# A change to a kernel

A Trainium2 kernel in raw Bass. Each change is traced through the code before it is run; then its result is given, and at the end why.

## The inputs

The reference program's inputs, by name, type and shape:

~~~text
L0_attn_hidden_states: float32 [16, 256, 128]
L0_attn_Wq: float32 [128, 128]
L0_attn_Wk: float32 [128, 128]
L0_attn_Wv: float32 [128, 128]
L0_attn_Wg: float32 [128, 128]
L0_attn_Wo: float32 [128, 128]
L0_attn_sk_w1: float32 [128, 16]
L0_attn_sk_w2: float32 [16, 256]
L0_attn_sk_b2: float32 [256]
L0_attn_sv_w1: float32 [128, 16]
L0_attn_sv_w2: float32 [16, 256]
L0_attn_sv_b2: float32 [256]
L0_attn_gnorm_w: float32 [32]
L0_ffn_router_ln_w: float32 [128]
L0_ffn_router_ln_b: float32 [128]
L0_ffn_router_w: float32 [128, 8]
L0_ffn_router_b: float32 [8]
L0_ffn_exp_ln_w: float32 [8, 128]
L0_ffn_exp_ln_b: float32 [8, 128]
L0_ffn_w1: float32 [8, 128, 512]
L0_ffn_b1: float32 [8, 512]
L0_ffn_w2: float32 [8, 512, 128]
L0_ffn_b2: float32 [8, 128]
L0_ffn_out_ln_w: float32 [128]
L0_ffn_out_ln_b: float32 [128]
L0_c: float32 [16, 128]
L0_wmod: float32 [128, 768]
~~~

## The kernel

This version passes the check below. Parts that the changes do not touch are left out, as marked.

~~~python
import numpy as np
from contextlib import ExitStack
import concourse.bass as bass
from concourse import mybir
F32 = mybir.dt.float32
BF16 = mybir.dt.bfloat16
U32 = mybir.dt.uint32
ACT = mybir.ActivationFunctionType
ALU = mybir.AluOpType
AX = mybir.AxisListType
P = 128
NB = 16
T = 256
D = 128
H = 4
HD = D // H
M = 64
# ... lines 18 to 33 left out
STEPS = 12
NS = -(-(NC2 + NE - 1) // STEPS) * STEPS
NROUND = NS // STEPS
GROUPS = [(b, b + 1) for b in range(0, NB - 2, 2)] + [(NB - 2,), (NB - 1,)]
def build(nc, inp, out):
    with ExitStack() as ctx:
        def sb(name, shape, dt=F32):
            return ctx.enter_context(nc.sbuf_tensor(name, shape, dt))
# ... lines 42 to 48 stand in the diff
        low1 = sb("low1", [P, 2 * LOW])
        low2 = sb("low2", [P, 4, P])
        cosT, sinT = sb("cosT", [P, T]), sb("sinT", [P, T])
        ident = sb("ident", [P, P])
        headmean = sb("headmean", [P, P])
# ... lines 54 to 84 left out
        ctx = ExitStack()
# ... lines 86 to 93 left out
        iota_j = sb("iota_j", [1, NS])
        mv1 = sb("mv1", [P, 2, 2]); st1 = sb("st1", [P, 2, 6]); ve1 = sb("ve1", [P, 2]); rs1 = sb("rs1", [P, 2])
        mv2 = sb("mv2", [P, 2, 2]); st2 = sb("st2", [P, 2, 6]); ve2 = sb("ve2", [P, 2]); rs2 = sb("rs2", [P, 2])
        mv3 = sb("mv3", [P, 2, 2]); st3 = sb("st3", [P, 2, 6]); ve3 = sb("ve3", [P, 2]); rs3 = sb("rs3", [P, 2])
# ... lines 98 to 106 stand in the diff
        g_sb, eg = sb("g_sb", [P, 2, T]), sb("eg", [P, 2, T])
        gate = sb("gate", [P, 4, T])
        wkT = sb("wkT", [P, 2, 2, T])
        wvT = sb("wvT", [P, 4, 2, T])
        z = sb("z", [P, 2, 4, T])
        r0 = sb("r0", [P, 4, T])
        rz = sb("rz", [P, 2, 4, T])
        wk_tok = sb("wk_tok", [P, 2, 2, H * M])
        S_sb = sb("S_sb", [P, 3, 512])
        A_sb = sb("A_sb", [P, 3, 512])
        eps_col = sb("eps_col", [P, 1])[:]
# ... lines 118 to 130 stand in the diff
            xhat_rdy ropemul_rdy lg2_rdy  lgsub_rdy t1_rdy on_rdy  rsum_rdy clip_rdy z_rdy
            set_route pad_fill pad_st endrow_rdy bt_rdy wb_st oh_rdy rank_mm slot_rdy xs_st tot_mm table_rdy
            rstd1_rdy gate_rdy wob_rdy rstd2_rdy s_masked rope_rdy rstd3_rdy a_masked egc_rdy pnorm_rdy dve_chain""".split()
        S = {n: sem(n) for n in names}
        def need(eng, name, batch):
            if isinstance(batch, int) and not 0 <= batch < NB:
                return
            eng.wait_ge(S[name], batch + 1)
        def need_apart(eng, name, batch):
            eng.wait_ge(S["vec_tp"], 1)
            need(eng, name, batch)
        def live(batch):
            return not isinstance(batch, int) or 0 <= batch < NB
# ... lines 144 to 146 left out
        def group_ending(batch):
            for g, group in enumerate(GROUPS):
# ... lines 149 to 151 left out
        SENT = {b: group[-1] + 5 + (n if group[-1] < NB - 3 else 0) for group in GROUPS for n, b in enumerate(group)}
        def columns(g):
            return 4 * len(GROUPS[g])
        def group_tiles(g):
            return slice(2 * GROUPS[g][0], 2 * GROUPS[g][-1] + 2)
# ... lines 157 to 165 left out
        block = ctx.enter_context(nc.Block())
        @block.sync
        def _(sp):
            xv = inp["x"].rearrange("b (c p) d -> p (b c) d", p=P)
            sp.dma_start(x_sb[:, 0:4, :], xv[:, 0:4, :]).then_inc(S["ld_x0"], 16)
            sp.wait_ge(S["ld_c"], 16)
            for dst, name in ((Wq, "Wq"), (Wk, "Wk")):
                sp.dma_start(dst[:], inp[name]).then_inc(S["ld_qk"], 16)
            for dst, name in ((Wqr, "Wq"), (Wkr, "Wk")):
                dv = dst[:].rearrange("p (h two c) -> p h two c", h=H, two=2)
                sv = inp[name].rearrange("p (h two c) -> p h two c", h=H, two=2)
                for half in range(2):
                    sp.dma_start(dv[:, :, half, :], sv[:, :, 1 - half, :]).then_inc(S["ld_qk"], 16)
            for dst, name in ((Wv, "Wv"), (Wg, "Wg"), (Wo, "Wo"), (cosT, "cosT"), (sinT, "sinT"), (routw, "router_w")):
                sp.dma_start(dst[:], inp[name]).then_inc(S["ld_w"], 16)
            sp.dma_start(low1[:, 0:LOW], inp["sk_w1"]).then_inc(S["ld_w"], 16)
            sp.dma_start(low1[:, LOW:2 * LOW], inp["sv_w1"]).then_inc(S["ld_w"], 16)
            sp.dma_start(rbias[:], inp["router_b"].partition_broadcast(P)).then_inc(S["ld_w"], 16)
            sp.dma_start(x_sb[:, 4:NT, :], xv[:, 4:NT, :]).then_inc(S["ld_x"], 16)
            sp.dma_start(bt_sb[:, :, B2 - FF:B2 - FF + D], inp["b2"].rearrange("e d -> (e d)").partition_broadcast(P).rearrange("p (e d) -> p e d", e=NE)).then_inc(S["ld_b2"], 16)
            sp.dma_start(w2s[:], inp["w2"].rearrange("e (c p) d -> p e c d", p=P)).then_inc(S["ld_ffn"], 16)
            sp.wait_ge(S["mod_rdy"], 2)
            sp.dma_start(mod_dram, mod_rows[:]).then_inc(S["mod_st"], 16)
            sp.wait_ge(S["mod_st"], 16)
            sp.wait_ge(S["ld_b2"], 16)
# ... lines 191 to 213 left out
        def _(pool):
            def gate_step(a, k):
                need(pool, "sig_rdy", a)
                nc.gpsimd.tensor_tensor(gate[:, k, :], g_sb[:, k % 2, :], eg[:, k % 2, :], ALU.mult).then_inc(S["gate_rdy"], 1)
# ... lines 218 to 234 stand in the diff
            nc.gpsimd.memset(ones_b[:], 1.0)
            nc.gpsimd.memset(keep[:], 1.0).then_inc(S["set_route"], 1)
            pool.wait_ge(S["set_route"], 1)
            nc.gpsimd.iota(padrow[:, :, D], pattern=[[2 * P, 2 * NE]], base=SPARE, channel_multiplier=2, **small)
            nc.gpsimd.memset(padrow[:, :, D + 1], -1.0)
            nc.gpsimd.affine_select(out=upper[:], in_=upper[:], compare_op=ALU.is_ge, fill=0.0, base=0,
                                    pattern=[[-1, P]], channel_multiplier=1)
            nc.gpsimd.memset(keep[:, :, 0], 0.0)
            nc.gpsimd.iota(iota_e[:], pattern=[[1, NE]], base=0, channel_multiplier=0, **small)
            nc.gpsimd.iota(bt_sb[:, :, EXPERT - FF], pattern=[[1, NE]], base=0, channel_multiplier=0, **small)
            nc.gpsimd.iota(iota_j[:], pattern=[[1, NS]], base=0, channel_multiplier=0, **small)
            nc.gpsimd.iota(ebase[:], pattern=[[REGION, NE]], base=1 - P, channel_multiplier=0, **small)
            nc.gpsimd.memset(onehot[:, 0, :, 0], 0.0)
            nc.gpsimd.iota(region_base[:], pattern=[[REGION // P, NE], [0, CMAX]], base=0, channel_multiplier=0, **small)
            nc.gpsimd.iota(xrow[:, :, D], pattern=[[2, NT]], base=0, channel_multiplier=NC2, **small).then_inc(S["set_route"], 1)
# ... lines 250 to 259 left out
            def iteration(i, k):
                a, b, c, e, d = i, i - 1, i - 2, i - 3, i - 4
                kb, kc, ke, kd = (k - 1) % 4, (k - 2) % 4, (k - 3) % 4, (k - 4) % 4
# ... lines 263 to 265 left out
                if live(b):
                    gate_step(b, kb)
                if live(c):
                    pool.wait_ge(S[f"modb_ld{kc}"], slot_loads(c, kc))
                    if isinstance(c, int) and c == 0:
                        pool.wait_ge(S["vec_rdy"], 2)
                    need(pool, "out_mm", c - 2)
# ... lines 273 to 282 stand in the diff
                    nc.gpsimd.tensor_tensor(rs2[:], ve2[:], halves[:], ALU.pow).then_inc(S["rstd2_rdy"], 1)
# ... lines 284 to 294 stand in the diff
                if live(e):
                    need(pool, "ve3_rdy", e)
# ... lines 297 to 306 stand in the diff
                        v = lgs[:, kb % 2, tile, :].rearrange("p (h m) -> p h m", h=H)
# ... lines 308 to 320 stand in the diff
        @block.scalar
        def _(act):
            act.wait_ge(S["set_zero"], 1)
            rows = ((R_C, NB, "c"), (R_LNW, NE, "exp_ln_w"), (R_LNB, NE, "exp_ln_b"), (R_B1, NE * NC, "b1"), (R_RW, 1, "router_ln_w"), (R_RB, 1, "router_ln_b"))
            for r, n, name in rows:
# ... lines 326 to 328 left out
                act.dma_start(vec_rows[r:r + n, :], src).then_inc(S["ld_c" if name == "c" else "ld_rows"], 16)
            act.dma_start(vec_rows[R_GN:R_GN + 1, :].rearrange("o (h c) -> o h c", h=H),
                          inp["gnorm_w"].unsqueeze(0).unsqueeze(1).broadcast_to([1, H, HD])).then_inc(S["ld_rows"], 16)
            act.dma_start(wmod[:], inp["wmod"]).then_inc(S["ld_wmod"], 16)
            nc.scalar.preload_act_table_set("natural_log_exp_and_others")
            act.wait_ge(S["vec_rdy"], 1)
            nc.scalar.activation(cT[:, 1, :], cT[:, 0, :], ACT.Exp, scale=-1.0).then_inc(S["silu_e"], 1)
            for n, w2, bias in ((0, "sk_w2", "sk_b2"), (1, "sv_w2", "sv_b2")):
                act.dma_start(low2[n * LOW:(n + 1) * LOW, 2 * n:2 * n + 2, :],
                              inp[w2].rearrange("r (a c) -> r a c", a=2)).then_inc(S["low2_ld"], 16)
                act.dma_start(low2[2 * LOW:2 * LOW + 1, 2 * n:2 * n + 2, :],
                              inp[bias].unsqueeze(0).rearrange("o (a c) -> o a c", a=2)).then_inc(S["low2_ld"], 16)
            def iteration(i, k):
                a, b, c, e, d = i, i - 1, i - 2, i - 3, i - 4
                kb, kc, kd = (k - 1) % 4, (k - 2) % 4, (k - 4) % 4
                if live(b):
                    need(act, "wkT_tp", b)
                    need(act, "lg_mm", b - 2)
                    nc.scalar.copy(wk_tok[:, kb % 2, :, :], b3[:].rearrange("p (c n) -> p c n", c=2)).then_inc(S["wk_tok_rdy"], 1)
                if live(e):
                    need(act, "ms_mm", e)
                    need(act, "t1_rdy", e - 1)
                    nc.scalar.activation(rs[:], b6[:, 0:T], ACT.Ln, bias=eps_col).then_inc(S["rsln_rdy"], 1)
                    need(act, "rsln_rdy", e)
                    nc.scalar.activation(rs[:], rs[:], ACT.Exp, scale=-0.5).then_inc(S["rs_rdy"], 1)
                if live(b):
                    need(act, "z_rdy", b)
                    need(act, "rz_rdy", b - 1)
                    nc.scalar.activation(r0[:], z[:, kb % 2, :, :], ACT.Ln).then_inc(S["lnz_rdy"], 1)
# ... lines 358 to 360 left out
                if live(a):
                    if isinstance(a, int) and a == 0:
                        act.wait_ge(S["mod_rdy"], 1)
                    need(act, "xT_tp", a)
                    need(act, "glt_mm", a - 2)
                    nc.scalar.activation(hT[:, k % 2, :], b3[:, 0:T], ACT.Identity, bias=saT[:, bass.ds(a, 1)],
                                         scale=caT[:, bass.ds(a, 1)]).then_inc(S["hT_rdy"], 1)
                if live(d):
# ... lines 369 to 380 stand in the diff
                    nc.scalar.copy(v_tok[:, k, :, :], b3[:, 0:T].rearrange("p (c n) -> p c n", c=2)).then_inc(S["v_rdy"], 1)
                if live(d):
                    need(act, "rlog_mm", d)
                    nc.scalar.copy(rlog[:, bass.ds(d * 2, 2), :], b3[:, T:T + 2 * NE].rearrange("p (c n) -> p c n", c=2)).then_inc(S["rlog_rdy"], 1)
                if live(a):
                    need(act, "glt_mm", a)
                    need(act, "skv_mm", a - 2)
                    nc.scalar.copy(lT[0:2 * LOW, k % 2, :], b3[0:2 * LOW, T:2 * T]).then_inc(S["lT_rdy"], 1)
                if live(a):
                    need(act, "gate_rdy", a - 2)
# ... lines 391 to 403 stand in the diff
                if live(a):
                    need(act, "skv_mm", a)
                    need(act, "a_mm", a - 4)
                    nc.scalar.activation(wkT[:, k % 2, :, :], b4[:].rearrange("p (c n) -> p c n", c=2), ACT.Exp).then_inc(S["wkexp_rdy"], 1)
                    nc.scalar.activation(wvT[:, k, :, :], b5[:].rearrange("p (c n) -> p c n", c=2), ACT.Exp).then_inc(S["wexp_rdy"], 1)
                if live(c):
                    need(act, "oT_mm", c)
                    need(act, "ms_mm", c - 1)
# ... lines 412 to 424 left out
        def _(dve):
# ... lines 426 to 432 left out
                ins.then_inc(S["dve_chain"], 1)
                return chain[0]
            link(nc.vector.memset(vec_rows[:], 0.0))
            nc.vector.memset(low2[:], 0.0).then_inc(S["set_zero"], 1)
# ... lines 437 to 444 stand in the diff
            link(nc.vector.tensor_copy(vecT[:, 0:NROW], b3[:, 0:NROW]))
            nc.vector.tensor_copy(cT[:, 0, :], vecT[:, R_C:R_C + NB]).then_inc(S["vec_rdy"], 1)
            dve.wait_ge(S["silu_e"], 1)
            link(nc.vector.tensor_scalar(cT[:, 1, :], cT[:, 1, :], 1.0, None, ALU.add))
            link(nc.vector.reciprocal(cT[:, 2, :], cT[:, 1, :]))
            nc.vector.tensor_tensor(cT[:, 3, :], cT[:, 0, :], cT[:, 2, :], ALU.mult).then_inc(S["silu_rdy"], 1)
            dve.wait_ge(S["mod_mm"], 1)
            nc.vector.tensor_copy(saT[:], b3[:, 0:NB])
            nc.vector.tensor_scalar(caT[:], b3[:, NB:2 * NB], 1.0, None, ALU.add).then_inc(S["mod_rdy"], 1)
            def modulation_rows():
                for n, m in ((0, GA), (1, GB)):
                    g = b7[0:NB, m * D:(m + 1) * D]
                    link(nc.vector.tensor_copy(mod_tmp[:, n, 0, :], g))
                    link(nc.vector.scalar_tensor_tensor(out=mod_tmp[:, n, 1, :], in0=mod_tmp[:, n, 0, :], scalar=-1.0,
                                                        in1=mod_tmp[:, n, 0, :], op0=ALU.mult, op1=ALU.max))
                    nc.vector.tensor_scalar(mod_tmp[:, n, 1, :], mod_tmp[:, n, 1, :], 0.25, None, ALU.max)
                    link(nc.vector.tensor_scalar(mod_tmp[:, n, 0, :], mod_tmp[:, n, 0, :], 0.0, 2.0, ALU.is_ge, ALU.mult))
                    nc.vector.scalar_tensor_tensor(out=mod_rows[:, m * D:(m + 1) * D], in0=mod_tmp[:, n, 0, :], scalar=-1.0,
                                                   in1=mod_tmp[:, n, 1, :], op0=ALU.add, op1=ALU.mult)
                nc.vector.tensor_copy(mod_rows[:, SB_ * D:(SB_ + 1) * D], b7[0:NB, SB_ * D:(SB_ + 1) * D])
                nc.vector.tensor_scalar(mod_rows[:, CB * D:(CB + 1) * D], b7[0:NB, CB * D:(CB + 1) * D], 1.0, None,
                                        ALU.add).then_inc(S["mod_rdy"], 1)
# ... lines 467 to 470 left out
            def ln_moments(st, mv, ve, n):
# ... lines 472 to 474 left out
                nc.vector.tensor_scalar(ve[:], mv[:, :, 1], EPS, None, ALU.add).then_inc(S[f"ve{n}_rdy"], 1)
# ... lines 476 to 479 left out
            def normalize(dst2, src2, mv, r):
                for tile in range(2):
                    last = nc.vector.tensor_scalar(dst2[tile], src2[tile], mv[:, tile, 0:1], r[:, tile:tile + 1],
                                                   ALU.subtract, ALU.mult)
# ... lines 484 to 486 left out
            def choose(g):
                tiles, n, buf, w = group_tiles(g), columns(g) // 2, g % 2, columns(g)
# ... lines 489 to 507 left out
                if w == CMAX:
                    scanned = [t[:].rearrange("p e c -> p (e c)") if t is keep else t[:, buf].rearrange("p e c -> p (e c)") for t in (seen, keep, onehot)]
                    nc.vector.tensor_tensor_scan(scanned[0], scanned[1], scanned[2], 0.0, ALU.mult, ALU.add).then_inc(S["oh_rdy"], 1)
# ... lines 511 to 517 left out
            def place(g):
                buf, w = g % 2, columns(g)
# ... lines 520 to 522 left out
                nc.vector.tensor_reduce(slot_f[:, 0:w], ranks[:, :, 0:w].rearrange("p e c -> p c e"), AX.X, ALU.add).then_inc(S["dve_chain"], 1)
# ... lines 524 to 526 left out
            def iteration(i, k):
                a, b, c, e = i, i - 1, i - 2, i - 3
                kb, kc, ke = (k - 1) % 4, (k - 2) % 4, (k - 3) % 4
                if live(a):
                    if isinstance(a, int) and a == 0:
                        dve.wait_ge(S["ld_x0"], 16)
                    if isinstance(a, int) and a == 2:
                        dve.wait_ge(S["ld_x"], 16)
                    sums1 = ln_sums([x_tile(a, 0), x_tile(a, 1)], st1)
                if live(b):
                    need(dve, "clip_rdy", b)
                    for j in range(4):
                        w = wkT[:, kb % 2, j, :] if j < 2 else wvT[:, kb, j - 2, :]
                        last = nc.vector.tensor_tensor_scan(z[:, kb % 2, j, :], ones[:], w, 0.0, ALU.mult, ALU.add)
# ... lines 541 to 546 left out
                if live(e):
                    need(dve, "rs_rdy", e)
                    nc.vector.tensor_tensor(onT1[:], b7[:, 0:T], rs[:], ALU.mult).then_inc(S["t1_rdy"], 1)
                if live(e):
                    need(dve, "t1_rdy", e)
                    need(dve, "gate_rdy", e)
                    nc.vector.tensor_tensor(onT[:, ke % 2, :], onT1[:], gate[:, ke, :], ALU.mult).then_inc(S["on_rdy"], 1)
                if live(a):
                    need(dve, "rstd1_rdy", a)
                    need(dve, "xT_tp", a - 2)
                    normalize([xn[:, k % 2, t, :] for t in range(2)], [x_tile(a, 0), x_tile(a, 1)], mv1, rs1).then_inc(S["xn_rdy"], 1)
                    if isinstance(a, int) and a == 0:
                        modulation_rows()
                        dve.wait_ge(S["ld_w"], 16 * N_W)
                        nc.vector.tensor_scalar(Wog[:], Wo[:], vecT[:, R_GN:R_GN + 1], None, ALU.mult)
                        nc.vector.tensor_scalar(routwg[:], routw[:], vecT[:, R_RW:R_RW + 1], None, ALU.mult).then_inc(S["vec_rdy"], 1)
                        dve.wait_ge(S["rb_mm"], 1)
                        nc.vector.tensor_tensor(rbias[:], b6[:, 0:NE], rbias[:], ALU.add).then_inc(S["rb_rdy"], 1)
# ... lines 565 to 568 left out
                if live(b):
                    need(dve, "r0_rdy", b)
                    last = nc.vector.tensor_tensor(z[:, kb % 2, :, :], z[:, kb % 2, :, :], r0[:], ALU.mult)
                    nu = mark(last)
                if live(e):
                    need(dve, "out_mm", e)
                    xe = x_sb[:, bass.ds(e * 2, 2), :]
                    nc.vector.tensor_tensor(xe, xe, b7[:, 0:T].rearrange("p (c n) -> p c n", c=2), ALU.add).then_inc(S["x1_rdy"], 1)
# ... lines 577 to 589 stand in the diff
                if live(a):
                    need(dve, "qk_mm", a)
                    need(dve, "rope_rdy", a - 2)
                    for n, bank in ((0, b4), (2, b5)):
                        nc.vector.tensor_tensor(rot[:, k % 2, n, :], bank[:, 0:T], cosT[:], ALU.mult)
                        last = nc.vector.tensor_tensor(rot[:, k % 2, n + 1, :], bank[:, T:2 * T], sinT[:], ALU.mult)
                    last.then_inc(S["ropemul_rdy"], 1)
                if live(b):
                    dve.wait_ge(S["dve_chain"], nu)
                    nc.vector.scalar_tensor_tensor(out=rz[:, kb % 2, :, :], in0=z[:, kb % 2, :, :], scalar=-2.0, in1=r0[:],
                                                   op0=ALU.add, op1=ALU.mult).then_inc(S["rz_rdy"], 1)
                if live(e):
# ... lines 602 to 605 left out
                    link(nc.vector.tensor_tensor(h2a[:], xn2[:], cb, ALU.mult))
                    nc.vector.tensor_tensor(h2[:], h2a[:], sbb, ALU.add).then_inc(S["h2_rdy"], 1)
                if live(b):
                    need(dve, "lg_mm", b)
                    need(dve, "lgtok_tp", b - 2)
                    need(dve, "rz_rdy", b)
                    nc.vector.scalar_tensor_tensor(out=lg2[:, kb % 2, :, :], in0=b7[:].rearrange("p (c n) -> p c n", c=2),
                                                   scalar=-float(HD) ** -0.5, in1=rz[:, kb % 2, 0:2, :],
                                                   op0=ALU.mult, op1=ALU.mult).then_inc(S["lg2_rdy"], 1)
                if live(e):
                    need_apart(dve, "h2_rdy", e)
                    ln_stats([h2[:, t, :] for t in range(2)], st3, mv3, ve3, 3)
                if live(b):
                    need(dve, "lgtok_tp", b)
                    need(dve, "pT_tp", b - 2)
                    lgv = b6[:].rearrange("p (g m) -> p g m", m=M)
                    link(nc.vector.tensor_reduce(mx[:].rearrange("p c h -> p (c h)"), lgv, AX.X, ALU.max))
                    nc.vector.tensor_tensor(lgs[:, kb % 2, :, :].rearrange("p c (h m) -> p (c h) m", h=H), lgv,
                                            mx[:].rearrange("p c h -> p (c h)").unsqueeze(2).broadcast_to([P, 2 * H, M]),
# ... lines 625 to 631 left out
                if live(b):
                    need(dve, "pexp_rdy", b)
                    need(dve, "pnorm_rdy", b - 1)
                    sums = mark(nc.vector.tensor_reduce(mx[:].rearrange("p c h -> p (c h)"),
                                                        lgs[:, kb % 2, :, :].rearrange("p c (h m) -> p (c h) m", h=H), AX.X, ALU.add))
                if live(a):
                    for w, exp_done, done in ((wkT[:, k % 2, :, :], "wkexp_rdy", "wkclip_rdy"), (wvT[:, k, :, :], "wexp_rdy", "clip_rdy")):
# ... lines 639 to 649 left out
            nc.vector.tensor_copy(endrow[:], b6[0:1, 0:NE]).then_inc(S["endrow_rdy"], 1)
            link(tt(count_i[:], b6[0:1, 0:NE], ebase[:], ALU.subtract))
            link(ts(count_i[:], count_i[:], 7, None, ALU.logical_shift_right))
            link(ts(ntile[:], count_i[:], 1.0, None, ALU.max))
            link(nc.vector.tensor_tensor_scan(tend[:], ones[0:1, 0:NE], ntile[:], 0.0, ALU.mult, ALU.add))
            link(ts(jump[:], ntile[:], -1.0, float(REGION // P), ALU.mult, ALU.add))
            link(tt(past[:], iota_j[:].unsqueeze(1).broadcast_to([1, NE, NS]), tend[:].unsqueeze(2).broadcast_to([1, NE, NS]), ALU.is_ge))
            link(nc.vector.tensor_reduce(exp_f[:], past[:].rearrange("p e s -> p s e"), AX.X, ALU.add))
            link(tt(past[:], past[:], jump[:].unsqueeze(2).broadcast_to([1, NE, NS]), ALU.mult))
            nc.vector.tensor_scalar(exp_i[:], exp_f[:], float(NE - 1), None, ALU.min)
            link(nc.vector.tensor_reduce(row_f[:], past[:].rearrange("p e s -> p s e"), AX.X, ALU.add))
            link(tt(row_f[:], row_f[:], iota_j[:], ALU.add))
            ts(row_i[:], row_f[:], float(P), None, ALU.mult).then_inc(S["table_rdy"], 1)
# ... lines 663 to 669 stand in the diff
            tp(b3[:, 0:P], vec_rows[:], ident[:]).then_inc(S["vec_tp"], 1)
            pe.wait_ge(S["silu_rdy"], 1)
            pe.wait_ge(S["ld_wmod"], 16)
            mm(b3[:, 0:NB], wmod[:, 0:D], cT[:, 3, :], start=True, stop=True)
            mm(b3[:, NB:2 * NB], wmod[:, D:2 * D], cT[:, 3, :], start=True, stop=True)
            mm(b7[0:NB, :], cT[:, 3, :], wmod[:, 2 * D:6 * D], start=True, stop=True).then_inc(S["mod_mm"], 1)
            pe.wait_ge(S["ld_qk"], 16 * N_QK)
            pe.wait_ge(S["set_dve"], 1)
            pe.wait_ge(S["mod_rdy"], 1)
            def rank(g):
                buf, w = g % 2, columns(g)
                o = b7[:, T:T + NE * w].rearrange("p (e c) -> p e c", e=NE)
                pe.wait_ge(S["oh_rdy"], g + 1)
                mm(o, ones_b[:], seen[:, buf, :, 1:1 + w], start=True, stop=False)
                mm(o, ones_b[:], region_base[:, :, 0:w], start=False, stop=False)
                mm(o, upper[:], onehot[:, buf, :, 1:1 + w], start=False, stop=True).then_inc(S["rank_mm"], 1)
            def iteration(i, k):
                a, b, c, e, d = i, i - 1, i - 2, i - 3, i - 4
                kb, kc, ke, kd = (k - 1) % 4, (k - 2) % 4, (k - 3) % 4, (k - 4) % 4
                if live(b):
                    need(pe, "wkclip_rdy", b)
                    need(pe, "eg_rdy", b)
                    for ch in range(2):
                        for pair in range(2):
                            last = tp(b3[:, ch * T + pair * P:ch * T + (pair + 1) * P],
                                      wkT[:, kb % 2, pair, ch * P:(ch + 1) * P], ident[:])
                    last.then_inc(S["wkT_tp"], 1)
# ... lines 697 to 702 left out
                if live(e):
                    need(pe, "sq_rdy", e)
                    need(pe, "lgsub_rdy", c)
                    need(pe, "px_rdy", e)
                    mm(b6[:, 0:T], headmean[:], sq[:], start=True, stop=True).then_inc(S["ms_mm"], 1)
# ... lines 708 to 718 stand in the diff
                    if isinstance(d, int):
                        need(pe, "rlog_rdy", d - 1)
                    for tile in range(2):
                        last = tp(b3[:, T + tile * P:T + (tile + 1) * P], xrow[:, 2 * d + tile, 0:D], ident[:])
                    last.then_inc(S["xhatT_tp"], 1)
                if live(a):
                    need(pe, "xn_rdy", a)
                    need(pe, "wk_tok_rdy", b)
                    for tile in range(2):
                        last = tp(b3[:, tile * P:(tile + 1) * P], xn[:, k % 2, tile, :], ident[:])
                    last.then_inc(S["xT_tp"], 1)
                if live(e):
                    need(pe, "on_rdy", e)
                    need(pe, "wob_rdy", e)
                    if group_ending(i - 5) is not None:
                        pe.wait_ge(S["slot_rdy"], group_ending(i - 5) + 1)
                    for tile in range(2):
                        last = mm(b7[:, tile * D:(tile + 1) * D], onT[:, ke % 2, tile * P:(tile + 1) * P], Wob[:, ke % 2, :],
                                  start=True, stop=True)
                    last.then_inc(S["out_mm"], 1)
                if live(c):
                    need(pe, "pnorm_rdy", c)
                    need(pe, "rsln_rdy", c - 1)
                    for pair in range(2):
                        for tile in range(2):
                            last = tp(b6[:, pair * T + tile * P:pair * T + (tile + 1) * P],
                                      lgs[:, kc % 2, tile, pair * P:(pair + 1) * P], ident[:])
                    last.then_inc(S["pT_tp"], 1)
                if live(a):
# ... lines 748 to 750 left out
                    for bank, w, wr in ((b4, Wq, Wqr), (b5, Wk, Wkr)):
                        mm(bank[:, 0:T], w[:], hh, start=True, stop=True)
                        last = mm(bank[:, T:2 * T], wr[:], hh, start=True, stop=True)
                    last.then_inc(S["qk_mm"], 1)
                if live(d):
                    need(pe, "xhatT_rdy", d)
                    for tile in range(2):
                        last = mm(b3[:, T + tile * NE:T + (tile + 1) * NE], xhatT[:, kd % 2, tile * P:(tile + 1) * P], routwg[:],
                                  start=True, stop=True)
                    last.then_inc(S["rlog_mm"], 1)
                if live(a):
                    if isinstance(a, int) and a == 0:
                        pe.wait_ge(S["ld_w"], 16 * N_W)
                        pe.wait_ge(S["low2_ld"], 64)
                        mm(b6[:, 0:NE], vecT[:, R_RB:R_RB + 1].broadcast_to([P, P]), routw[:], start=True, stop=True).then_inc(S["rb_mm"], 1)
                    need(pe, "xhatT_rdy", d)
                    for tile in range(2):
                        last = mm(b3[:, tile * D:(tile + 1) * D], hT[:, k % 2, tile * P:(tile + 1) * P], Wv[:], start=True, stop=True)
                    last.then_inc(S["v_mm"], 1)
                if live(b):
                    need(pe, "s_masked", b)
                    need(pe, "wk_tok_rdy", b)
                    need(pe, "x1_rdy", e)
                    for pair in range(2):
                        for ch in range(2):
                            for half in range(2):
# ... lines 777 to 784 stand in the diff
                    need(pe, "v_rdy", a)
                    need(pe, "rlog_rdy", d)
                    mm(b3[0:2 * LOW, T:2 * T], low1[:], hT[:, k % 2, :], start=True, stop=True)
                    mm(b3[:, 0:T], Wg[:], hT[:, k % 2, :], start=True, stop=True).then_inc(S["glt_mm"], 1)
# ... lines 789 to 801 stand in the diff
                    for tile in range(2):
                        for pair in range(2):
                            last = tp(b6[:, tile * T + pair * P:tile * T + (pair + 1) * P],
                                      lg2[:, kb % 2, pair, tile * P:(tile + 1) * P], ident[:])
                    last.then_inc(S["lgtok_tp"], 1)
                if live(a):
                    need(pe, "lT_rdy", a)
                    need(pe, "ropemul_rdy", a)
                    for n in range(4):
                        last = mm((b4, b5)[n // 2][:, (n % 2) * T:(n % 2 + 1) * T], low2[:, n, :], lT[:, k % 2, :], start=True, stop=True)
                    last.then_inc(S["skv_mm"], 1)
                if live(c):
                    need(pe, "a_masked", c)
                    need(pe, "lg2_rdy", b)
# ... lines 816 to 822 stand in the diff
                if isinstance(i, int):
                    if i == 0:
                        pe.wait_ge(S["mod_rdy"], 2)
            pipeline(pe, iteration)
            pe.wait_ge(S["slot_rdy"], len(GROUPS) - 1)
            rank(len(GROUPS) - 1)
            g = len(GROUPS) - 1
            mm(b6[:, 0:NE], ones_b[:], seen[:, g % 2, :, columns(g)], start=True, stop=False)
            mm(b6[:, 0:NE], ones_b[:], region_base[:, :, 0], start=False, stop=True).then_inc(S["tot_mm"], 1)
        ctx.close()
        ctx = outer
        LAG_T, LAG_U, LAG_D, LAG_S = 3, 4, 5, 7
# ... lines 835 to 918 left out
        def _(pool):
            nc.gpsimd.memset(halves4[:], -0.5).then_inc(S["f_halves"], 1)
            pool.wait_ge(S["f_halves"], 1)
            def step(n, k):
                kk = (k - LAG_S) % STEPS
                if has_tile(n, k - LAG_S):
                    need_tile(pool, "idxr_rdy", n, k - LAG_S)
                    need_tile(pool, "y_rdy", n, k - LAG_S)
                    nc.gpsimd.indirect_dma_start(y_dram, bass.IndirectOffsetOnAxis(idxr[:, kk % RING["scat"]:kk % RING["scat"] + 1], 0),
                                                 y[:, kk % RING["scat"], :], None).then_inc(S[f"scat{kk % RING['scat']}"], 16)
            for j in range(NS + LAG_S):
                step(j // STEPS, j % STEPS)
            for g in range(NG + 2):
# ... lines 932 to 936 left out
                if g >= 2:
# ... lines 938 to 940 left out
                    nc.gpsimd.tensor_tensor(xg_, xg_, yo[:, g % 2], ALU.add).then_inc(S["out_rdy"], 1)
        @block.scalar
        def _(act):
# ... lines 944 to 947 left out
            def step(n, k):
                if has_tile(n, k - LAG_U):
                    kk = (k - LAG_U) % STEPS
# ... lines 951 to 977 left out
        def _(dve):
# ... lines 979 to 990 left out
            dve.wait_ge(S["ld_ffn"], 16)
            dve.wait_ge(S["table_rdy"], 1)
            def step(n, k):
                if has_tile(n, k - LAG_T):
                    kk = (k - LAG_T) % STEPS
# ... lines 996 to 999 left out
                    nc.vector.scalar_tensor_tensor(out=idxr[:, s:s + 1], in0=xg[:, g, D + 1:D + 2], scalar=wbg[:, r, EXPERT:EXPERT + 1],
                                                   in1=xg[:, g, D:D + 1], op0=ALU.not_equal, op1=ALU.add).then_inc(S["idxr_rdy"], 1)
                    need_tile(dve, "up_mm", n, k - LAG_T - 2)
                    need_tile(dve, "tile_tp", n, k - LAG_T)
                    ts(xgT[:, kk % 2, :], tile_bank[kk % 2][:, 0:P], wbg[:, r, LNW:LNW + 1], wbg[:, r, LNB:LNB + 1], ALU.mult, ALU.add).then_inc(S["xgT_rdy"], 1)
                    e = dve.value_load(at(exp_i, n, k - LAG_T), min_val=0, max_val=NE - 1)
                    need_tile(dve, "down_mm", n, k - LAG_T - 2)
                    nc.vector.tensor_copy(w2c[:, kk % 2], w2s[:, bass.ds(e, 1), :, :].squeeze(1)).then_inc(S["w2c_rdy"], 1)
                if has_tile(n, k - LAG_D):
                    kk = (k - LAG_D) % STEPS
                    need_ring(dve, "scat", n, k - LAG_D - RING["scat"])
                    need_tile(dve, "down_mm", n, k - LAG_D)
                    tt(y[:, kk % RING["scat"], :], down_bank[kk % 2][:, 0:D], wbg[:, kk % RING["wb"], B2:B2 + D], ALU.add).then_inc(S["y_rdy"], 1)
            def output_factors(n, b0, w):
                gv = gbb[:, bass.ds(b0, w), :]
                tt(outw[:, bass.ds(b0, w), :], gv, olw[:].unsqueeze(1).broadcast_to([P, w, D]), ALU.mult)
                tt(gv, gv, olb[:].unsqueeze(1).broadcast_to([P, w, D]), ALU.mult).then_inc(S["outb_rdy"], 1)
                dve.wait_ge(S["outb_rdy"], n)
                xv = x_sb[:, bass.ds(b0 * 2, 2 * w), :].rearrange("p (b c) d -> p b c d", c=2)
                tt(xv, xv, gv.unsqueeze(2).broadcast_to([P, w, 2, D]), ALU.add).then_inc(S["f_fin"], 1)
# ... lines 1020 to 1026 left out
            for g in range(NG + 1):
# ... lines 1028 to 1035 left out
                if g >= 1:
                    dve.wait_ge(S["rs4_rdy"], g)
                    nc.vector.scalar_tensor_tensor(out=nmr[:, (g - 1) % 2, :], in0=mv4[:, (g - 1) % 2, :, 0], scalar=-1.0, in1=rs4[:, (g - 1) % 2, :],
                                                   op0=ALU.mult, op1=ALU.mult).then_inc(S["nmr_rdy"], 1)
# ... lines 1040 to 1044 left out
                if g < NG:
# ... lines 1046 to 1050 left out
                    ts(ve4[:], mv4[:, g % 2, :, 1], EPS, None, ALU.add).then_inc(S["ve4_rdy"], 1)
                if g >= 1:
# ... lines 1053 to 1057 left out
                    tt(v(yo[:, (g - 1) % 2]), v(yn[:]), outw[:, b0:b0 + GROUP // 2, :].unsqueeze(2).broadcast_to([P, GROUP // 2, 2, D]), ALU.mult).then_inc(S["yo_rdy"], 1)
        @block.tensor
        def _(pe):
            mm = nc.tensor.matmul
            def step(n, k):
                if has_tile(n, k - LAG_T):
                    kk = k - LAG_T
                    need_tile(pe, "xgT_rdy", n, kk - 2)
                    need_ring(pe, "gath", n, kk)
                    nc.tensor.transpose(tile_bank[kk % 2][:, 0:P], xg[:, kk % RING["gath"], 0:D], ident[:]).then_inc(S["tile_tp"], 1)
                if has_tile(n, k - LAG_U):
                    kk = k - LAG_U
# ... lines 1070 to 1075 left out
                if has_tile(n, k - LAG_D):
                    kk = k - LAG_D
# ... lines 1078 to 1090 left out
def rope_tables():
    half = HD // 2
# ... lines 1093 to 1108 left out
~~~

## The check

Each version is built for the chip and then run in the instruction-level simulator with its race detector on. The run must end, and the outputs must be finite and agree with the reference within bounds. A version can fail by a data race, a semaphore race, a deadlock, NaN or inf, wrong values, a read of memory that it has not written, or a refusal by the build. The simulator fills memory that was never written with NaN and refuses most reads of bytes that still belong to an earlier tile.

## Change 1, to the kernel above

~~~diff
--- before.py
+++ after.py
@@ -42,7 +42,8 @@
         outer = ctx
         def sem(name):
             return outer.enter_context(nc.semaphore(name))
-        banks = [ctx.enter_context(nc.psum_tensor(f"bank{i}", [P, 512], F32)) for i in range(8)]
+        sa_ps = ctx.enter_context(nc.psum_tensor("sa_ps", [P, 3, 512], F32))
+        banks = [sa_ps[:, i, :] for i in range(3)] + [ctx.enter_context(nc.psum_tensor(f"bank{i}", [P, 512], F32))[:] for i in range(3, 8)]
         b3, b4, b5, b6, b7 = banks[3:]
         x_sb = sb("x_sb", [P, NT, D])
         Wq, Wqr, Wk, Wkr, Wv, Wg, Wo, Wog = [sb(n, [P, D]) for n in ("Wq", "Wqr", "Wk", "Wkr", "Wv", "Wg", "Wo", "Wog")]
@@ -98,9 +99,7 @@
         xn = sb("xn", [P, 2, 2, D])
         hT = sb("hT", [P, 2, T])
         rot = sb("rot", [P, 2, 4, T])
-        Qx = sb("Qx", [P, 2, H, T])
-        qT = sb("qT", [P, T])
-        headmask = sb("headmask", [P, H, 2])
+        qT = sb("qT", [P, 2, T])
         kT = sb("kT", [P, 2, T])
         lT = sb("lT", [P, 2, T])
         v_tok = sb("v_tok", [P, 4, 2, D])
@@ -118,13 +117,13 @@
         lg2 = sb("lg2", [P, 2, 2, T])
         mx = sb("mx", [P, 2, H]); rsum = sb("rsum", [P, 2, H])
         lgs = sb("lgs", [P, 2, 2, H * M])
-        Px = sb("Px", [P, 2, H, T])
+        Px = sb("Px", [P, 2, 2, T])
         sq = sb("sq", [P, T]); rs = sb("rs", [P, T]); onT1 = sb("onT1", [P, T]); onT = sb("onT", [P, 2, T])
         Wob = sb("Wob", [P, 2, D])
         xn2 = sb("xn2", [P, 2, D]); h2 = sb("h2", [P, 2, D]); h2a = sb("h2a", [P, 2, D])
         xhatT = sb("xhatT", [P, 2, T])
-        names = """ld_x0 ld_x ld_qk ld_w ld_c ld_wmod ld_rows ld_ffn ld_b2 set_pool set_dve set_zero low2_ld vec_tp vec_rdy silu_e silu_rdy mod_mm mod_rdy mod_st q_rdy modb_ld0 modb_ld1 modb_ld2 modb_ld3
-            wkT_tp out_mm pT_tp s_mm s_mm01 a_mm01 wkexp_rdy wkclip_rdy s_copied01 a_copied01 xT_tp xhatT_tp qk_mm v_mm rlog_mm lg_mm a_mm glt_mm lgtok_tp oT_mm skv_mm ms_mm
+        names = """ld_x0 ld_x ld_qk ld_w ld_c ld_wmod ld_rows ld_ffn ld_b2 set_pool set_dve set_zero low2_ld vec_tp vec_rdy silu_e silu_rdy mod_mm mod_rdy mod_st modb_ld0 modb_ld1 modb_ld2 modb_ld3
+            wkT_tp out_mm pT_tp s_mm wkexp_rdy wkclip_rdy xT_tp xhatT_tp qk_mm v_mm rlog_mm lg_mm a_mm glt_mm lgtok_tp oT_mm skv_mm ms_mm
             lnz_rdy r0_rdy wk_tok_rdy s_copied hT_rdy xhatT_rdy v_rdy rlog_rdy a_copied lT_rdy eg_rdy sq_rdy wexp_rdy pexp_rdy
             rb_mm rb_rdy  rsln_rdy rs_rdy sigln_rdy sig_rdy
               ve1_rdy xn_rdy px_rdy  rz_rdy x1_rdy   ve2_rdy   h2_rdy   ve3_rdy
@@ -218,17 +217,15 @@
             nc.gpsimd.memset(ident[:], 1.0).then_inc(S["set_pool"], 1)
             nc.gpsimd.memset(headmean[:], 1.0 / HD).then_inc(S["set_pool"], 1)
             nc.gpsimd.memset(halves[:], -0.5).then_inc(S["set_pool"], 1)
-            nc.gpsimd.memset(headmask[:], 1.0).then_inc(S["set_pool"], 1)
-            pool.wait_ge(S["set_pool"], 4)
+            pool.wait_ge(S["set_pool"], 3)
             nc.gpsimd.affine_select(out=ident[:], in_=ident[:], compare_op=ALU.is_equal, fill=0.0, base=0,
                                     pattern=[[-1, P]], channel_multiplier=1).then_inc(S["set_pool"], 1)
-            for n, hm in enumerate((headmean[:].rearrange("p (h c) -> p h c", h=H), headmask[:])):
-                w = hm.shape[2]
-                nc.gpsimd.affine_select(out=hm, in_=hm, compare_op=ALU.is_ge, fill=0.0, base=0,
-                                        pattern=[[-HD, H], [0, w]], channel_multiplier=1).then_inc(S["set_pool"], 1)
-                pool.wait_ge(S["set_pool"], 6 + 2 * n)
-                nc.gpsimd.affine_select(out=hm, in_=hm, compare_op=ALU.is_ge, fill=0.0, base=HD - 1,
-                                        pattern=[[HD, H], [0, w]], channel_multiplier=-1).then_inc(S["set_pool"], 1)
+            hm = headmean[:].rearrange("p (h c) -> p h c", h=H)
+            nc.gpsimd.affine_select(out=hm, in_=hm, compare_op=ALU.is_ge, fill=0.0, base=0,
+                                    pattern=[[-HD, H], [0, HD]], channel_multiplier=1).then_inc(S["set_pool"], 1)
+            pool.wait_ge(S["set_pool"], 5)
+            nc.gpsimd.affine_select(out=hm, in_=hm, compare_op=ALU.is_ge, fill=0.0, base=HD - 1,
+                                    pattern=[[HD, H], [0, HD]], channel_multiplier=-1).then_inc(S["set_pool"], 1)
             small = dict(allow_small_or_imprecise_dtypes=True)
             nc.gpsimd.memset(padrow[:], 0.0)
             nc.gpsimd.memset(upper[:], -1.0)
@@ -273,10 +270,8 @@
                     nc.gpsimd.tensor_tensor(Wob[:, kc % 2, :], Wog[:], modb[:, kc, GA * D:(GA + 1) * D],
                                             ALU.mult).then_inc(S["wob_rdy"], 1)
                 if live(b):
-                    need_apart(pool, "s_copied01", b)
-                    causal01(S_sb)
-                    need_apart(pool, "s_copied", b)
-                    causal2(S_sb, "s_masked")
+                    need(pool, "s_copied", b)
+                    causal(S_sb, "s_masked")
                 scatter_some(i, 0)
                 if live(e):
                     need(pool, "ve2_rdy", e)
@@ -284,11 +279,7 @@
                 if live(a):
                     need(pool, "ropemul_rdy", a)
                     need(pool, "s_mm", a - 2)
-                    nc.gpsimd.tensor_tensor(qT[:], rot[:, k % 2, 0, :], rot[:, k % 2, 1, :], ALU.add).then_inc(S["q_rdy"], 1)
-                if live(a):
-                    need_apart(pool, "q_rdy", a)
-                    for h in range(H):
-                        nc.gpsimd.tensor_scalar(Qx[:, k % 2, h, :], qT[:], headmask[:, h, 0:1], 1.0, ALU.mult, ALU.mult)
+                    nc.gpsimd.tensor_tensor(qT[:, k % 2, :], rot[:, k % 2, 0, :], rot[:, k % 2, 1, :], ALU.add)
                     nc.gpsimd.tensor_tensor(kT[:, k % 2, :], rot[:, k % 2, 2, :], rot[:, k % 2, 3, :],
                                             ALU.add).then_inc(S["rope_rdy"], 1)
                 scatter_some(i, 1)
@@ -297,10 +288,8 @@
                     nc.gpsimd.tensor_tensor(rs3[:], ve3[:], halves[:], ALU.pow).then_inc(S["rstd3_rdy"], 1)
                 scatter_some(i, 2)
                 if live(c):
-                    need_apart(pool, "a_copied01", c)
-                    causal01(A_sb)
-                    need_apart(pool, "a_copied", c)
-                    causal2(A_sb, "a_masked")
+                    need(pool, "a_copied", c)
+                    causal(A_sb, "a_masked")
                 if live(b):
                     need(pool, "rsum_rdy", b)
                     for tile in range(2):
@@ -308,13 +297,12 @@
                         last = nc.gpsimd.tensor_tensor(v, v, rsum[:, tile, :].unsqueeze(2).broadcast_to([P, H, M]), ALU.mult)
                     last.then_inc(S["pnorm_rdy"], 1)
                 scatter_some(i, 3)
-            def causal01(buf):
-                d = buf[:, 0:2, :].rearrange("p two (h t) -> p (two h) t", h=2)[:, :, 0:P]
-                nc.gpsimd.affine_select(out=d, in_=d, compare_op=ALU.is_ge, fill=0.0, base=0, pattern=[[0, H], [1, P]], channel_multiplier=-1)
-            def causal2(buf, name):
-                d = buf[:, 2, :].rearrange("p (h t) -> p h t", h=H)
-                nc.gpsimd.affine_select(out=d, in_=d, compare_op=ALU.is_ge, fill=0.0, base=0, pattern=[[0, H], [1, P]],
-                                        channel_multiplier=-1).then_inc(S[name], 1)
+            def causal(buf, name):
+                d = buf[:].rearrange("p n (b t) -> p n b t", t=P)
+                for blocks in (d[:, :, 0:3:2, :], d[:, 0:2, 3, :]):
+                    last = nc.gpsimd.affine_select(out=blocks, in_=blocks, compare_op=ALU.is_ge, fill=0.0, base=0,
+                                                   pattern=[[0, n] for n in blocks.shape[1:-1]] + [[1, P]], channel_multiplier=-1)
+                last.then_inc(S[name], 1)
             pipeline(pool, iteration)
             for column in range(4):
                 scatter(NB - 1, column)
@@ -369,12 +357,8 @@
                     need(act, "xhatT_tp", d)
                     nc.scalar.copy(xhatT[:, kd % 2, :], b3[:, T:2 * T]).then_inc(S["xhatT_rdy"], 1)
                 if live(b):
-                    need(act, "s_mm01", b)
-                    for n in range(2):
-                        last = nc.scalar.copy(S_sb[:, n, :], banks[n][:])
-                    last.then_inc(S["s_copied01"], 1)
                     need(act, "s_mm", b)
-                    nc.scalar.copy(S_sb[:, 2, :], banks[2][:]).then_inc(S["s_copied"], 1)
+                    nc.scalar.copy(S_sb[:], sa_ps[:]).then_inc(S["s_copied"], 1)
                 if live(a):
                     need(act, "v_mm", a)
                     need(act, "oT_mm", a - 4)
@@ -391,13 +375,9 @@
                     nc.scalar.copy(g_sb[:, k % 2, :], b3[:, 0:T])
                     nc.scalar.activation(eg[:, k % 2, :], b3[:, 0:T], ACT.Exp, scale=-1.0).then_inc(S["eg_rdy"], 1)
                 if live(c):
-                    need(act, "a_mm01", c)
+                    need(act, "a_mm", c)
                     need(act, "oT_mm", c - 2)
-                    for n in range(2):
-                        last = nc.scalar.copy(A_sb[:, n, :], banks[n][:])
-                    last.then_inc(S["a_copied01"], 1)
-                    need(act, "a_mm", c)
-                    nc.scalar.copy(A_sb[:, 2, :], banks[2][:]).then_inc(S["a_copied"], 1)
+                    nc.scalar.copy(A_sb[:], sa_ps[:]).then_inc(S["a_copied"], 1)
                 if live(b):
                     need(act, "lgsub_rdy", b)
                     nc.scalar.activation(lgs[:, kb % 2, :, :], lgs[:, kb % 2, :, :], ACT.Exp).then_inc(S["pexp_rdy"], 1)
@@ -437,8 +417,6 @@
             nc.vector.memset(ones[:], 1.0)
             nc.vector.memset(sq[:], 1.0)
             nc.vector.memset(eps_col, EPS)
-            nc.vector.memset(Qx[:], 0.0)
-            nc.vector.memset(Px[:], 0.0)
             link(nc.vector.memset(lT[:], 0.0))
             nc.vector.memset(lT[2 * LOW:2 * LOW + 1, :, :], 1.0).then_inc(S["set_dve"], 1)
             dve.wait_ge(S["vec_tp"], 1)
@@ -577,13 +555,8 @@
                 if live(c):
                     need(dve, "pT_tp", c)
                     need(dve, "a_mm", c - 2)
-                    for pair in range(2):
-                        for half in range(2):
-                            q = slice(half * M, (half + 1) * M)
-                            last = nc.vector.scalar_tensor_tensor(
-                                out=Px[q, kc % 2, 2 * pair + half, :], in0=b6[q, pair * T:(pair + 1) * T], scalar=-1.0,
-                                in1=rz[q, kc % 2, 2 + pair, :], op0=ALU.mult, op1=ALU.mult)
-                    last.then_inc(S["px_rdy"], 1)
+                    nc.vector.scalar_tensor_tensor(out=Px[:, kc % 2, :, :], in0=b6[:].rearrange("p (c n) -> p c n", c=2), scalar=-1.0,
+                                                   in1=rz[:, kc % 2, 2:4, :], op0=ALU.mult, op1=ALU.mult).then_inc(S["px_rdy"], 1)
                 if live(e):
                     need_apart(dve, "x1_rdy", e)
                     ln_stats([x_tile(e, 0), x_tile(e, 1)], st2, mv2, ve2, 2)
@@ -663,7 +636,17 @@
         @block.tensor
         def _(pe):
             mm, tp = nc.tensor.matmul, nc.tensor.transpose
-            pe.wait_ge(S["set_pool"], 9)
+            def causal_blocks(product):
+                for s, cols in ((0, slice(0, T)), (1, slice(T, T + P))):
+                    for h in range(3):
+                        product(h, s, s, sa_ps[:, h, cols])
+                product(3, 0, 0, sa_ps[:, 0:3:2, T + P:2 * T])
+                return product(3, 1, 1, sa_ps[:, 1, T + P:2 * T])
+            def causal_part(buf, h, ch):
+                if h < 3:
+                    return buf[:, h, 0:T] if ch == 0 else buf[:, h, T:T + P]
+                return buf[:, 0:3:2, T + P:2 * T] if ch == 0 else buf[:, 1, T + P:2 * T]
+            pe.wait_ge(S["set_pool"], 6)
             pe.wait_ge(S["set_route"], 2)
             pe.wait_ge(S["ld_c"], 16)
             pe.wait_ge(S["ld_rows"], 16 * 6)
@@ -708,11 +691,11 @@
                 if live(b):
                     need(pe, "rope_rdy", b)
                     need(pe, "a_copied", b - 2)
-                    kk = kT[:, kb % 2, :]
-                    for n in range(2):
-                        last = mm(banks[n][:], kk[:, 0:P], Qx[:, kb % 2, 2 * n:2 * n + 2, :], start=True, stop=True)
-                    last.then_inc(S["s_mm01"], 1)
-                    mm(banks[2][:], kk[:, P:T], Qx[:, kb % 2, :, P:T], start=True, stop=True).then_inc(S["s_mm"], 1)
+                    kk, qq = kT[:, kb % 2, :], qT[:, kb % 2, :]
+                    def scores(h, s, t, out):
+                        d = slice(h * HD, (h + 1) * HD)
+                        return mm(out, kk[d, s * P:(s + 1) * P], qq[d, t * P:T], start=True, stop=True)
+                    causal_blocks(scores).then_inc(S["s_mm"], 1)
                 if live(d):
                     need(pe, "xhat_rdy", d)
                     need(pe, "wk_tok_rdy", b)
@@ -777,8 +760,7 @@
                                 h = 2 * pair + half
                                 w = wk_tok[:, kb % 2, ch, h * M:(h + 1) * M]
                                 o = b7[half * M:(half + 1) * M, pair * T + ch * P:(pair + 1) * T]
-                                r = S_sb[:, pair, half * T:(half + 1) * T] if ch == 0 else \
-                                    S_sb[:, 2, h * P:(h + 1) * P]
+                                r = causal_part(S_sb, h, ch)
                                 last = mm(o, w, r, start=ch == 0, stop=ch == 1)
                     last.then_inc(S["lg_mm"], 1)
                 if live(a):
@@ -789,13 +771,10 @@
                 if live(c):
                     need(pe, "px_rdy", c)
                     need(pe, "s_copied", b)
-                    for pair in range(2):
-                        last = mm(banks[pair][:], wvT[:, kc, pair, 0:P], Px[:, kc % 2, 2 * pair:2 * pair + 2, :], start=True, stop=True)
-                    last.then_inc(S["a_mm01"], 1)
-                    for pair in range(2):
-                        last = mm(banks[2][:, pair * T:(pair + 1) * T], wvT[:, kc, pair, P:T],
-                                  Px[:, kc % 2, 2 * pair:2 * pair + 2, P:T], start=True, stop=True)
-                    last.then_inc(S["a_mm"], 1)
+                    def reads(h, s, t, out):
+                        m = slice((h % 2) * M, (h % 2 + 1) * M)
+                        return mm(out, wvT[m, kc, h // 2, s * P:(s + 1) * P], Px[m, kc % 2, h // 2, t * P:T], start=True, stop=True)
+                    causal_blocks(reads).then_inc(S["a_mm"], 1)
                 if live(b):
                     need(pe, "lg2_rdy", b)
                     need(pe, "px_rdy", c)
@@ -816,7 +795,7 @@
                     need(pe, "x1_rdy", e)
                     for ch in range(2):
                         for h in range(H):
-                            r = A_sb[:, h // 2, (h % 2) * T:(h % 2 + 1) * T] if ch == 0 else A_sb[:, 2, h * P:(h + 1) * P]
+                            r = causal_part(A_sb, h, ch)
                             last = mm(b7[h * HD:(h + 1) * HD, ch * P:T], v_tok[:, kc, ch, h * HD:(h + 1) * HD], r,
                                       start=ch == 0, stop=ch == 1)
                     last.then_inc(S["oT_mm"], 1)
~~~

### Trace

1. The diff, hunk by hunk.
- Banks 0 to 2 become one PSUM tensor `sa_ps` [P, 3, 512]; `b3` to `b7` become access patterns.
- `Qx` and `headmask` go; `qT` becomes [P, 2, T].
- `Px` shrinks to [P, 2, 2, T]; `q_rdy`, `s_mm01`, `a_mm01`, `s_copied01`, `a_copied01` go.
- Pool setup: `set_pool` counts change.
- Pool: one wait and `causal` for `S_sb`, later for `A_sb`; `qT` slot written without its own increment.
- `causal` replaces `causal01` and `causal2`.
- ScalarE: one copy of all of `sa_ps` into `S_sb`, and one into `A_sb`.
- VectorE: memsets of `Qx` and `Px` go; `Px` is written by one instruction.
- TensorE: `causal_blocks`, `causal_part`, wait `set_pool` 6, `scores`, `reads`, and the new operands of `lg_mm` and `oT_mm`.

2. `set_pool`. Three memsets give 3, and the wait is 3. The `ident` select gives 4, the first `headmean` select 5, the wait is 5, the second select 6. TensorE waits for 6, the full count. The old count was 4+1+4 = 9, matching the old constant. The wait for 5 needs both earlier selects. Closed.

3. Layout of `sa_ps`, with T = 256, P = 128. Heads 0 to 2: s=0 writes bank h columns 0:256, s=1 writes 256:384. Head 3, s=0: `sa_ps[:, 0:3:2, T + P:2 * T]` is bank 0 and bank 2, columns 384:512 each, shape [128, 2, 128]. Head 3, s=1 writes bank 1 columns 384:512. All 3 × 512 columns are written before the whole-tensor copy, so that copy reads nothing unwritten.

4. Is `product(3, 0, 0, sa_ps[:, 0:3:2, T + P:2 * T])` a legal matmul output? In `scores` it becomes `mm(out, kk[96:128, 0:128], qq[96:128, 0:256])`. The output's middle dim steps 1024 fp32 elements, 4096 bytes. Its first 128 columns lie at bytes 1536 to 2047 of the partition's tensor (bank 0), its second 128 at bytes 5632 to 6143 (bank 2). The Trainium skill, "PSUM — Partial Sum Buffer", states that each bank is a separate SRAM and that one matmul instruction can target one bank only. This output has 256 columns, under 512, but touches two banks. Every old matmul here wrote within one `banks[n]`. The operand breaks the rule as written; the same call recurs in `reads` with `wvT[64:128, ...]` and `Px[64:128, ...]`. It is emitted in the first iteration with b live, so it is met at build, before any run.

5. Row tiles in `scores`. `d` is 0:32, 32:64, 64:96, 96:128, and both operands start on the same partition, at 0/32/64/96, as the Trainium skill, "TensorE: Matmul & The Clock Gate", requires for the tile position. K = 32, M = 128, output from partition 0. The operand positions are legal by that page.

6. Do different row tiles share a bank with no wait between? Order: h0 bank 0, h1 bank 1, h2 bank 2 (s=0); the same three for s=1; then row 96 into banks 0 and 2; then row 96 into bank 1. The h2 s=1 matmul (row 64, bank 2) is directly followed by the row 96 matmul that writes bank 2, with no semaphore. The same PSUM page warns that two TensorE writes from different row tiles into one bank and quadrant collide. In `reads`, h2 uses rows 0:64 into bank 2, followed directly by h3 on rows 64:128 into banks 0 and 2. This is a second fault, a bank conflict, met only if the build accepts step 4.

7. Accumulation bits in `sa_ps`. Every product has `start=True, stop=True`; a start clears bits and leaves data, and nothing accumulates. The earlier blocks of each bank keep their values.

8. `causal`. `d` is [P, 3, 4, 128]. `d[:, :, 0:3:2, :]` masks blocks 0 and 2 of each bank: (s0, t0) and (s1, t1) for heads 0 to 2, both diagonal. `d[:, 0:2, 3, :]` masks bank 0 block 3 (head 3, s0, t0) and bank 1 block 3 (head 3, s1, t1). Bank 2 block 3 is (s0, t 128:256), off-diagonal, and stays whole. The patterns are [[0,3],[0,2],[1,128]] and [[0,2],[1,128]], matching the shapes. The two selects touch disjoint bytes, and the increment is on the last as in the old pair.

9. `causal_part` mirrors step 3: for h=3, ch=0 a [128, 2, 128] SBUF view of 256 elements against an output `pair * T : (pair + 1) * T` of 256 columns; for ch=1, 128 against 128. An SBUF moving operand with a step inside the row stays on its partition. Values agree with the writer's layout.

10. Waits on `sa_ps`. `scores(b)` waits `a_copied` b-2: at i=3, b=2, value 1, the copy of `A` batch 0 made at i=2. `reads(c)` waits `s_copied` b: at i=2, value 2. At c=15, b=16 is skipped, but `need(pe, "s_masked", 15)` one iteration earlier implies `s_copied` 16. ScalarE waits `s_mm` b and `a_mm` c, each on the last of eight matmuls, which complete in program order. The removed waits `s_mm01`, `a_mm01`, `s_copied01`, `a_copied01` are covered by these later ones.

11. Overwrite of `S_sb` by the copy at batch b against `lg_mm` b-1: `s_mm` b is issued after `lg_mm` b-1 on TensorE and completes after it. `A_sb`: `a_mm` c follows `oT_mm` c-1 likewise. Against Pool's masks: `lg_mm` b-1 waited `s_masked` b-1. Closed.

12. `qT` slot k%2: guarded by `need(pool, "s_mm", a - 2)`, and published by `rope_rdy` on the following `kT` add, the pattern the `Qx` writes had. The removed `q_rdy` wait guarded only the read of `qT` on Pool, which is gone. `need_apart` is dropped on Pool, which takes away its wait for `vec_tp` ≥ 1, long met.

13. `Px`. One instruction writes all of slot kc%2: `b6` as [P, 2, 256], `rz[:, kc % 2, 2:4, :]` [P, 2, 256]; one PSUM input. Partition half × pair gives head 2·pair+half, which `reads` picks with `m` and `h // 2`. `need(dve, "a_mm", c - 2)` guards reuse, and no zero fill is needed. The second phase's use of `banks` is in lines left out.

14. Weighing. Counts, masks, slots and waits hold. The two-bank matmul output of step 4 is present on every schedule and is a property of the operand, so it should be refused when the kernel is built. The row-tile conflict of step 6 would come second, at run time. The forecast is a refusal by the build.

Verdict before the run: the build refuses it (chance of passing: 14 in 100).

### Result

The version failed with a data race.

~~~text
PsumBankConflict: PSUM bank conflict (core 0): PE WRITE(sa_ps) and the earlier PE WRITE(sa_ps) both use PSUM bank 0, partitions 0-31, and nothing orders them: the earlier instruction is PE instruction #27 and engine PE is only synchronized with PE instructions through #19. PSUM collision: two Tensor Engine matmuls from different row tiles (stationary operands at SBUF partitions 0 and 96, tiling mode 32x128) write the same PSUM bank quadrant (partitions 0-127 and 0-127) without ordering. The PE array runs different row tiles of one tiling mode concurrently; on trn2 this is NRT error 1004 (PSUM_COLLISION) at 4 or more fp32 columns per matmul and silently wrong sums at 1-2 columns.
Prior Instruction I-3340 :  PE Matmult out=[dt.float32@sa_ps_set+256:[[1536, 128], [1, 128]]] in=[dt.float32@qT_set+128:[[512, 32], [1, 128]], dt.float32@kT_set+128:[[512, 32], [1, 128]]] start_tensor_calc=True stop_tensor_calc=True tile_size=(32, 128) tile_position=(0, 0) 
Current Instruction I-3343 :  PE Matmult out=[dt.float32@sa_ps_set+384:[[1536, 128], [1024, 2], [1, 128]]] in=[dt.float32@qT_set+49152:[[512, 32], [1, 256]], dt.float32@kT_set+49152:[[512, 32], [1, 128]]] start_tensor_calc=True stop_tensor_calc=True tile_size=(32, 128) tile_position=(96, 0) 
~~~

## Trying a fix

Step 6 found this conflict. The message's pair is head 0, s=1 (`sa_ps` offset 256, row tile 0) and head 3, s=0 (offset 384, row tile 96), both in bank 0. Head 3 needs a wait on the sixth product in `causal_blocks`, for `scores` and `reads`.

~~~diff
--- before.py
+++ after.py
@@ -124,5 +124,5 @@
         xhatT = sb("xhatT", [P, 2, T])
         names = """ld_x0 ld_x ld_qk ld_w ld_c ld_wmod ld_rows ld_ffn ld_b2 set_pool set_dve set_zero low2_ld vec_tp vec_rdy silu_e silu_rdy mod_mm mod_rdy mod_st modb_ld0 modb_ld1 modb_ld2 modb_ld3
-            wkT_tp out_mm pT_tp s_mm wkexp_rdy wkclip_rdy xT_tp xhatT_tp qk_mm v_mm rlog_mm lg_mm a_mm glt_mm lgtok_tp oT_mm skv_mm ms_mm
+            wkT_tp out_mm pT_tp s_mm s_mm01 a_mm01 wkexp_rdy wkclip_rdy xT_tp xhatT_tp qk_mm v_mm rlog_mm lg_mm a_mm glt_mm lgtok_tp oT_mm skv_mm ms_mm
             lnz_rdy r0_rdy wk_tok_rdy s_copied hT_rdy xhatT_rdy v_rdy rlog_rdy a_copied lT_rdy eg_rdy sq_rdy wexp_rdy pexp_rdy
             rb_mm rb_rdy  rsln_rdy rs_rdy sigln_rdy sig_rdy
@@ -637,8 +637,10 @@
         def _(pe):
             mm, tp = nc.tensor.matmul, nc.tensor.transpose
-            def causal_blocks(product):
+            def causal_blocks(product, part, batch):
                 for s, cols in ((0, slice(0, T)), (1, slice(T, T + P))):
                     for h in range(3):
-                        product(h, s, s, sa_ps[:, h, cols])
+                        last = product(h, s, s, sa_ps[:, h, cols])
+                last.then_inc(S[part], 1)
+                need(pe, part, batch)
                 product(3, 0, 0, sa_ps[:, 0:3:2, T + P:2 * T])
                 return product(3, 1, 1, sa_ps[:, 1, T + P:2 * T])
@@ -696,5 +698,5 @@
                         d = slice(h * HD, (h + 1) * HD)
                         return mm(out, kk[d, s * P:(s + 1) * P], qq[d, t * P:T], start=True, stop=True)
-                    causal_blocks(scores).then_inc(S["s_mm"], 1)
+                    causal_blocks(scores, "s_mm01", b).then_inc(S["s_mm"], 1)
                 if live(d):
                     need(pe, "xhat_rdy", d)
@@ -775,5 +777,5 @@
                         m = slice((h % 2) * M, (h % 2 + 1) * M)
                         return mm(out, wvT[m, kc, h // 2, s * P:(s + 1) * P], Px[m, kc % 2, h // 2, t * P:T], start=True, stop=True)
-                    causal_blocks(reads).then_inc(S["a_mm"], 1)
+                    causal_blocks(reads, "a_mm01", c).then_inc(S["a_mm"], 1)
                 if live(b):
                     need(pe, "lg2_rdy", b)
~~~

Matmuls complete in program order, so the increment on the sixth product covers heads 0 to 2 before head 3 writes any bank. Each semaphore rises once per batch and its wait asks for batch + 1, so no count is shared and no cycle forms. The larger risk is step 4's two-bank output, which the build let through but which a later check or the values may still expose. Chance of passing: 79 in 100.

The patched version stopped with an error in the simulator.

~~~text

~~~

### A second try, on top of the first

The `PsumBankConflict` no longer appears, but the new message is empty, so it proves neither that conflict cured everywhere nor the next fault. The likely one is what step 4 found and the first patch left: `product(3, 0, 0, sa_ps[:, 0:3:2, T + P:2 * T])`. Its 256 columns are 128 at bytes 1536 to 2047, bank 0, and 128 at bytes 5632 to 6143, bank 2. The Trainium skill, "PSUM — Partial Sum Buffer", lets one matmul target one bank. The build accepted it, yet the simulator must write it. The repair has to put each half in its own matmul, as `causal_blocks` serves `scores` and `reads`. Both products must then take a query slice as wide as their output, instead of always ending at T. The layout, the whole-tensor copies and `causal_part` can stay.

~~~diff
--- before.py
+++ after.py
@@ -643,5 +643,6 @@
                 last.then_inc(S[part], 1)
                 need(pe, part, batch)
-                product(3, 0, 0, sa_ps[:, 0:3:2, T + P:2 * T])
+                for t in range(2):
+                    product(3, 0, t, sa_ps[:, 2 * t, T + P:2 * T])
                 return product(3, 1, 1, sa_ps[:, 1, T + P:2 * T])
             def causal_part(buf, h, ch):
@@ -697,5 +698,5 @@
                     def scores(h, s, t, out):
                         d = slice(h * HD, (h + 1) * HD)
-                        return mm(out, kk[d, s * P:(s + 1) * P], qq[d, t * P:T], start=True, stop=True)
+                        return mm(out, kk[d, s * P:(s + 1) * P], qq[d, t * P:t * P + out.shape[-1]], start=True, stop=True)
                     causal_blocks(scores, "s_mm01", b).then_inc(S["s_mm"], 1)
                 if live(d):
@@ -776,5 +777,5 @@
                     def reads(h, s, t, out):
                         m = slice((h % 2) * M, (h % 2 + 1) * M)
-                        return mm(out, wvT[m, kc, h // 2, s * P:(s + 1) * P], Px[m, kc % 2, h // 2, t * P:T], start=True, stop=True)
+                        return mm(out, wvT[m, kc, h // 2, s * P:(s + 1) * P], Px[m, kc % 2, h // 2, t * P:t * P + out.shape[-1]], start=True, stop=True)
                     causal_blocks(reads, "a_mm01", c).then_inc(S["a_mm"], 1)
                 if live(b):
~~~

Every matmul output now stays in one bank: 256 or 128 columns for heads 0 to 2, and 128 for each part of head 3. The widths give the same query columns as before, and the three head 3 products share one row tile behind the existing wait. Increment counts do not change. Because the message was empty, the chief risk is that something else stopped the simulator. Chance of passing: 77 in 100.

The patched version passed the check.

The last run confirms the patched version in the simulator; it was not run on a chip. The two runs differ only in the split, so the two-bank product was what stopped the first try, although the empty message never said so, nor which property of that product was refused. The patch cures both faults. Head 3 now starts only after the products of heads 0 to 2 have completed, and one extra matmul is issued per call of `causal_blocks`. The conflict in `reads` was never reported by itself. No further place shows.

## Why change 1 failed

Two rules decide the case, both in the Trainium skill, "PSUM — Partial Sum Buffer". Two row tiles of one tiling mode may not write one bank and quadrant unordered, even at disjoint columns, and one matmul may target one bank only.

The passing kernel broke neither. Its products contracted over all 128 partitions, with `Qx` and `Px` zeroed outside each head, so no two row tiles existed, and each output lay in one `banks[n]`.

The conflict is real on a chip too: both matmuls of the message are far wider than the few columns at which error 1004 begins.

The trace in hindsight. Step 6 reached the conflict: "This is a second fault, a bank conflict, met only if the build accepts step 4." Step 4 named a real fault too, and the runs bear it out, but its stage was wrong: "so it is met at build", and step 14's "it should be refused when the kernel is built". The PSUM page was cited for the limit, not for a build check; the refusal was assumed. The build accepted the two-bank output, the race detector reported the row tiles first, and the simulator stopped on the output only once head 3 waited.

Step 6 named directly adjacent pairs: in `scores`, row 64 against row 96 on bank 2. The reported pair is on bank 0 and not adjacent, so adjacency was too narrow a test. Step 10 holds: completion in program order makes an increment on the last matmul sound, but it does not stop row tiles overlapping. Steps 2, 3 and 8 hold.

To carry over. When a change turns full-height matmuls into partition slices of the stationary operand, list for each PSUM bank and quadrant every row tile that writes it and look for a wait or an explicit drain between writes of different row tiles of one tiling mode, adjacent or not. Check apart from that that each output stays in one bank, and do not forecast a build refusal from a chip rule alone: the build may accept the operand and a later check may stop it.
